# Two-layer transformer: cross and self attention, feed-forward and mixture-of-experts blocks

A Trainium2 kernel in raw Bass, and a series of changes to it. Each change is traced through the code, then its result is given.

The kernel runs four attentions (`cross0`, `self0`, `self1`, `cross1`), each with a projection stage, a loop over 16 heads, and the norms, feed-forward and expert blocks around them. Every engine has its own instruction stream in one `nc.Block()`, and named semaphores such as `_probs`, `_batches` and `ctx_turned` order the streams against each other. In a head, Tensor writes scores to PSUM banks with `pass_b`, Scalar turns them into `probs` slots with `Exp`, and Tensor's `values` multiplies batches of slots into `ACC_BANK`. The slots form a ring across heads, so Scalar waits on `_batches` before it overwrites a slot. For `cross0` the context is also transposed bank by bank through PSUM banks 6 and 7 into `ctxT`, with Vector copying the even banks and Scalar the odd ones.

## The inputs

The reference program's inputs, by name, type and shape:

~~~text
x: float32 [1, 1024, 128]
ctx_1024: float32 [1, 6404, 128]
mask_BxS2_bk0: bool [1, 6404]
L0_xattn_Wq: float32 [128, 128]
L0_xattn_Wkv: float32 [128, 256]
L0_xattn_Wproj: float32 [128, 128]
L0_xattn_bproj: float32 [128]
L0_ffn_Wq: float32 [128, 128]
L0_ffn_Wk: float32 [128, 128]
L0_ffn_Wv: float32 [128, 128]
L0_ffn_Wo: float32 [128, 128]
L0_ffn_g1: float32 [128]
L0_ffn_b1: float32 [128]
L0_ffn_g2: float32 [128]
L0_ffn_b2: float32 [128]
L0_ffn_Wg: float32 [128, 8]
L0_ffn_W1: float32 [8, 128, 64]
L0_ffn_W2: float32 [8, 64, 128]
L1_xattn_Wq1: float32 [16, 128, 8]
L1_xattn_Wk1: float32 [16, 128, 8]
L1_xattn_Wv1: float32 [16, 128, 8]
L1_xattn_bv1: float32 [16, 8]
L1_xattn_Wq2: float32 [16, 128, 8]
L1_xattn_Wk2: float32 [16, 128, 8]
L1_xattn_Wv2: float32 [16, 128, 8]
L1_xattn_bv2: float32 [16, 8]
L1_xattn_g1: float32 [128]
L1_xattn_be1: float32 [128]
L1_xattn_g2: float32 [128]
L1_xattn_be2: float32 [128]
L1_xattn_g3: float32 [128]
L1_xattn_be3: float32 [128]
L1_xattn_Wf1: float32 [128, 512]
L1_xattn_bf1: float32 [512]
L1_xattn_Wf2: float32 [512, 128]
L1_xattn_bf2: float32 [128]
L1_ffn_router: float32 [128, 8]
L1_ffn_experts_gate: float32 [8, 128, 64]
L1_ffn_experts_up: float32 [8, 128, 64]
L1_ffn_experts_down: float32 [8, 64, 128]
L1_ffn_shared_gate: float32 [128, 128]
L1_ffn_shared_up: float32 [128, 128]
L1_ffn_shared_down: float32 [128, 128]
~~~

## The kernel

This version passes the check below. Parts that the changes do not touch are left out, as marked.

~~~python
from contextlib import ExitStack
import concourse.bass as bass
from concourse import mybir
F32 = mybir.dt.float32
BF16 = mybir.dt.bfloat16
U8 = mybir.dt.uint8
U32 = mybir.dt.uint32
ALU = mybir.AluOpType
ACT = mybir.ActivationFunctionType
AX_X = mybir.AxisListType.X
P = 128
N = 1024
NT = N // P
D = 128
H = 16
E = D // H
BANK = 512
HALVES = N // BANK
TERMS = 6
ROW_MAX = TERMS * E
ROW_MASK = ROW_MAX + 3
BIG = 2.0 ** 127
EPS = 1e-5
NX = 8
DX = 64
CX = NX * DX // P
DMA = 16
VCOLS = 16
def ceil_div(a, b):
    return -(-a // b)
class Attention:
    pass
def attention_plan(name, keys, causal, masked, b_banks, p_slots):
    a = Attention()
    a.name, a.keys, a.causal, a.masked = name, keys, causal, masked
    a.b_banks, a.p_slots = b_banks, p_slots
    a.key_tiles = ceil_div(keys, P)
    wide = 2 * BANK
    if causal:
        a.max_units = [(qt, 0, (qt + 1) * P) for qt in range(NT)]
    else:
        a.max_units = [(qt, k0, min(wide, keys - k0)) for qt in range(NT) for k0 in range(0, keys, wide)]
    a.segments = len(a.max_units) // NT
    a.ring_uses = len(a.max_units) + 1
    a.units = []
    for kt in range(a.key_tiles):
        for half in range(HALVES):
            low = kt * P - half * BANK if causal else 0
            if low < BANK:
                a.units.append((kt, half, 0 if kt < 2 else max(0, low)))
    nb = len(a.units)
    a.batches = [list(range(u, u + 4 if u + 8 <= nb else nb)) for u in range(0, nb - 3, 4)]
    a.batch_of = {u: b for b, units in enumerate(a.batches) for u in units}
    lag = 3
    a.batch_at = [b[-1] + lag for b in a.batches]
    a.batch_at[0] = a.batch_at[1]
    a.tail = [b for b, at in enumerate(a.batch_at) if at >= nb]
    a.evacuate_at = max(a.batch_at[b] - nb for b in a.tail) + 1
    assert (2 * nb) % b_banks == 0 and (2 * nb) % p_slots == 0
    first, last = ceil_div(nb, 12), (nb * 84) // 100
    total = sum(n for _, _, n in a.max_units)
    a.max_at, seen = [], 0
    for _, _, n in a.max_units:
        a.max_at.append(first + (last - first) * seen // total)
        seen += n
    a.turn_at = min(nb - 1, last + max(1, nb // 24))
    return a
def transformer(nc, io, out):
    cross0 = attention_plan("cross0", 6404, causal=False, masked=True, b_banks=3, p_slots=12)
    self0 = attention_plan("self0", N, causal=False, masked=False, b_banks=2, p_slots=16)
    self1 = attention_plan("self1", N, causal=True, masked=False, b_banks=3, p_slots=12)
    cross1 = attention_plan("cross1", 6404, causal=False, masked=False, b_banks=3, p_slots=12)
    attentions = [cross0, self0, self1, cross1]
    S = cross0.keys
    KT = cross0.key_tiles
    FULL = S // P
    REST = S - FULL * P
    with ExitStack() as ctx:
        def sb(name, shape, dt=F32):
            return ctx.enter_context(nc.sbuf_tensor(name, shape, dt))
        def dram(name, shape, dt):
            return nc.dram_tensor(name, shape, dt, kind="Internal").ap()
        sems = {}
        def sem(name):
            if name not in sems:
                sems[name] = ctx.enter_context(nc.semaphore(name))
            return sems[name]
        ps = ctx.enter_context(nc.psum_tensor("ps", [P, 8, BANK], F32))
        A_BANK, B_BANK, ACC_BANK = 0, 4, 7
# ... lines 90 to 94 left out
        by_key = sb("by_key", [P, KT, D])
        ctxT = sb("ctxT", [P, S])
        k_stage = sb("k_stage", [P, 2, S], BF16)
        q_stage = sb("q_stage", [P, 2, N], BF16)
# ... lines 99 to 103 left out
        den_parts = scratch[:, 4 * BANK:8 * BANK].rearrange("p (g q) -> p g q", g=4)
        maxima = sb("maxima", [P, NT, cross0.segments])
        neg_max = sb("neg_max", [P, NT])
        max_rest = sb("max_rest", [P, NT])
# ... lines 108 to 141 left out
        W = {}
        loads = []
        def weight(name, shape, source):
            W[name] = sb("w_" + name, shape)
            loads.append((W[name][:], source))
        def row_weight(name, source):
            weight(name, [P, D], source.partition_broadcast(P))
# ... lines 149 to 155 left out
        weight("v_self0", [P, D], io["L0_ffn_Wv"])
        weight("o_self0", [P, D], io["L0_ffn_Wo"])
        for n in ("g1", "b1", "g2", "b2"):
            row_weight("m_" + n, io["L0_ffn_" + n])
        weight("gate0", [P, NX], io["L0_ffn_Wg"])
        weight("up0", [P, NX, DX], io["L0_ffn_W1"].rearrange("e d h -> d e h"))
        weight("down0", [P, CX, D], io["L0_ffn_W2"].rearrange("(c a) h d -> (a h) c d", a=P // DX))
        for n, a in (("1", "self1"), ("2", "cross1")):
            for m in "qkv":
                weight(f"{m}_{a}", [P, H, E], io[f"L1_xattn_W{m}{n}"].rearrange("h d e -> d h e"))
            row_weight("v_bias_" + a, io["L1_xattn_bv" + n].rearrange("h e -> (h e)"))
        for n in ("g1", "be1", "g2", "be2", "g3", "be3"):
            row_weight("d_" + n, io["L1_xattn_" + n])
        weight("f1", [P, 4 * D], io["L1_xattn_Wf1"])
        weight("f1_bias", [P, 4], io["L1_xattn_bf1"].rearrange("(c p) -> p c", p=P))
        weight("f2", [P, 4, D], io["L1_xattn_Wf2"].rearrange("(c p) d -> p c d", p=P))
        row_weight("f2_bias", io["L1_xattn_bf2"])
        weight("router", [P, NX], io["L1_ffn_router"])
        weight("xgate", [P, NX, DX], io["L1_ffn_experts_gate"].rearrange("e d h -> d e h"))
        weight("xup", [P, NX, DX], io["L1_ffn_experts_up"].rearrange("e d h -> d e h"))
        weight("xdown", [P, CX, D], io["L1_ffn_experts_down"].rearrange("(c a) h d -> (a h) c d", a=P // DX))
        weight("sgate", [P, D], io["L1_ffn_shared_gate"])
        weight("sup", [P, D], io["L1_ffn_shared_up"])
        weight("sdown", [P, D], io["L1_ffn_shared_down"])
        def flat(w):
            return w[:] if len(w.shape) == 2 else w[:].rearrange("p a b -> p (a b)")
        for a in attentions:
            a.k_dram = dram("k_" + a.name, [3, P, a.keys], BF16)
            a.q_dram = dram("q_" + a.name, [H, TERMS * E, N], BF16)
            a.o_dram = dram("o_" + a.name, [4, 2, P, BANK], F32)
            a.q_jobs = HALVES
            a.jobs = [("q", c * BANK, BANK) for c in range(HALVES)]
            a.jobs += [("k", c, min(BANK, a.keys - c)) for c in range(0, a.keys, BANK)]
            a.v_banks = [(t, min(4, a.key_tiles - t)) for t in range(0, a.key_tiles, 4)]
        def size(a, kt):
            return min(P, a.keys - kt * P)
        block = ctx.enter_context(nc.Block())
        def head_phases(eng, phase):
            phase(-1, 1, True, False, False)
            phase(0, 0, True, True, False)
            with eng.Fori(0, (H - 2) // 2) as pair:
                phase(pair * 2 + 1, 1, True, True, True)
                phase(pair * 2 + 2, 0, True, True, True)
            phase(H - 1, (H - 1) % 2, False, True, True)
        @block.sync
        def _(sp):
            x_dram = io["x"].rearrange("a (t p) d -> p (a t) d", p=P)
            ctx_dram = io["ctx_1024"].rearrange("a s d -> (a s) d")
            sp.dma_start(x[:], x_dram).then_inc(sem("x_in"), DMA)
            for dst, src in loads[:n_first]:
                sp.dma_start(dst, src).then_inc(sem("first_weights_in"), DMA)
            for t in range(0, FULL, 4):
                n = min(4, FULL - t)
                sp.dma_start(by_key[:, t:t + n, :],
                             ctx_dram[t * P:(t + n) * P, :].rearrange("(t p) d -> p t d", p=P)
                             ).then_inc(sem(f"ctx_in{t // 4}"), DMA)
            sp.dma_start(by_key[0:REST, FULL, :], ctx_dram[FULL * P:S, :]).then_inc(sem("ctx_rest_in"), DMA)
            def load_mask_row():
                sp.wait_ge(sem("stages_cleared"), 2)
                sp.wait_ge(sem("drop_row_ready"), 1)
                for b in range(2):
                    sp.dma_start(k_stage[ROW_MASK:ROW_MASK + 1, b, :], drop_row).then_inc(sem("rows_in"), DMA)
                for b in range(2):
                    sp.dma_start(q_stage[ROW_MASK:ROW_MASK + 1, b, :], ones_row[:]).then_inc(sem("rows_in"), DMA)
                sp.wait_ge(sem("rows_in"), 4 * DMA)
            def clear_mask_row():
                for b in range(2):
                    sp.dma_start(q_stage[ROW_MASK:ROW_MASK + 1, b, :], zeros_row[0:1, :]).then_inc(sem("rows_in"), DMA)
                sp.wait_ge(sem("rows_in"), 6 * DMA)
            def store_parts(a):
                for i, (kind, c0, n) in enumerate(a.jobs):
                    sp.wait_ge(sem(a.name + "_part3"), i + 1)
                    src = parts[:, i % 2]
# ... lines 229 to 231 left out
                    else:
                        for term, part in enumerate((0, 0, 0, 1, 1, 2)):
                            sp.dma_start(a.q_dram[:, term * E:(term + 1) * E, c0:c0 + n],
                                         src[:, part, 0:n]).then_inc(sem(a.name + f"_stored{i % 2}"), DMA)
                for par in range(2):
                    n = sum(1 if kind == "k" else TERMS for i, (kind, _, _) in enumerate(a.jobs) if i % 2 == par)
                    sp.wait_ge(sem(a.name + f"_stored{par}"), DMA * n)
            def attention(a):
                nb = len(a.units)
                def stage(h, par):
                    done = sem(a.name + "_staged")
                    rows = bass.ds(h * E, E)
                    sp.dma_start(k_stage[0:3 * E, par, 0:a.keys], a.k_dram[0:3, rows, :]).then_inc(done, DMA)
                    sp.dma_start(k_stage[3 * E:5 * E, par, 0:a.keys], a.k_dram[0:2, rows, :]).then_inc(done, DMA)
                    sp.dma_start(k_stage[5 * E:6 * E, par, 0:a.keys], a.k_dram[0, rows, :]).then_inc(done, DMA)
                    sp.dma_start(q_stage[0:ROW_MAX, par, :], a.q_dram[h]).then_inc(done, DMA)
                    sp.dma_start(q_stage[ROW_MAX:ROW_MASK, par, :], zeros_row[:]).then_inc(done, DMA)
                def put_maxima(h, par):
                    sp.wait_ge(sem(a.name + "_max_read"), (h + 1) * a.ring_uses)
                    sp.dma_start(q_stage[ROW_MAX:ROW_MASK, par, :].rearrange("a (t q) -> a t q", t=NT),
                                 max_rows[:]).then_inc(sem(a.name + "_max_in"), DMA)
                def store_out(h):
                    sp.wait_ge(sem(a.name + "_acc_copied"), h + 1)
                    for g in range(4):
                        sp.dma_start(a.o_dram[g, :, bass.ds(h * E, E), :],
                                     acc_out[32 * g:32 * g + VCOLS, :]).then_inc(sem(a.name + "_acc_free"), DMA)
                def phase(h, par, has_a, has_b, tail):
                    if has_a:
                        if tail:
                            sp.wait_ge(sem(a.name + "_scores"), h * nb)
                        stage(h + 1, 1 - par)
                    if tail:
                        store_out(h - 1)
                    if has_a:
                        put_maxima(h + 1, 1 - par)
# ... lines 267 to 271 left out
            load_mask_row()
            store_parts(cross0)
            for dst, src in loads[n_first:]:
                sp.dma_start(dst, src, allow_slow_non_contiguous=True).then_inc(sem("weights_in"), DMA)
            attention(cross0)
            clear_mask_row()
            for a in attentions[1:]:
# ... lines 279 to 284 left out
        def _(pool):
            chain = [0]
            def link(ins):
                chain[0] += 1
                ins.then_inc(sem("pool_chain"), 1)
                pool.wait_ge(sem("pool_chain"), chain[0])
# ... lines 291 to 311 left out
            def split(a):
                for i, (kind, c0, n) in enumerate(a.jobs):
                    b = i % 2
                    pool.wait_ge(sem(a.name + "_part1"), i + 1)
                    if i >= 2:
                        pool.wait_ge(sem(a.name + "_part3"), i - 1)
                    nc.gpsimd.tensor_tensor(rest[:, b, 0:n], whole[:, b, 0:n], parts[:, b, 0, 0:n],
                                            ALU.subtract).then_inc(sem(a.name + "_rest"), 1)
            def stage_values(a):
                nav = len(a.batches)
                def stage(h, par):
                    src = by_key[:, :, bass.ds(h * E, E)]
                    full = a.keys // P
                    nc.gpsimd.tensor_copy(v_stage[:, par, 0:full, 0:E],
                                          src[:, 0:full, :]).then_inc(sem(a.name + "_v_staged"), 1)
                    left = a.keys - full * P
                    if left:
                        nc.gpsimd.tensor_copy(v_stage[0:left, par, full, 0:E],
                                              src[0:left, full, :]).then_inc(sem(a.name + "_v_staged"), 1)
                pool.wait_ge(sem(a.name + "_v_ready"), len(a.v_banks))
                stage(0, 0)
                stage(1, 1)
                with pool.Fori(0, (H - 2) // 2) as pair:
                    for par in range(2):
                        h = pair * 2 + 2 + par
                        pool.wait_ge(sem(a.name + "_batches"), (h - 1) * nav)
                        stage(h, par)
            pool.wait_ge(sem("v_cleared"), 1)
# ... lines 340 to 343 left out
        def _(act):
            chain = [0]
            count = {"ln": 0, "turn": 0}
            def link(ins):
                chain[0] += 1
                ins.then_inc(sem("act_chain"), 1)
                act.wait_ge(sem("act_chain"), chain[0])
            def layer_norm():
                count["ln"] += 1
                act.wait_ge(sem("ln_variance"), count["ln"])
                nc.scalar.activation(std[:], var_eps[:], ACT.Sqrt).then_inc(sem("ln_std"), 1)
            def turned():
                count["turn"] += 1
                act.wait_ge(sem("turn_psum0"), count["turn"])
                nc.scalar.activation(xT[:, 0:BANK], ps[:, 6, :], ACT.Copy).then_inc(sem("turn_out"), 1)
            def evacuate_ctx(i):
                t, n = cross0.v_banks[i]
                act.wait_ge(sem("ctx_turned"), i + 1)
                w = min(S, (t + n) * P) - t * P
                nc.scalar.activation(ctxT[:, t * P:t * P + w], ps[:, 6 + i % 2, 0:w],
                                     ACT.Copy).then_inc(sem("ctxT_odd"), 1)
            def split(a):
                jobs = a.jobs
                for i in range(len(jobs) + 1):
                    if a is cross0 and i % 2 == 1 and i < len(a.v_banks):
                        evacuate_ctx(i)
                    if i < len(jobs):
                        kind, c0, n = jobs[i]
                        b = i % 2
                        act.wait_ge(sem(a.name + "_whole"), i + 1)
                        if i >= 2:
                            done = sum(1 if k == "k" else TERMS for j, (k, _, _) in enumerate(jobs[:i - 1]) if j % 2 == b)
                            act.wait_ge(sem(a.name + f"_stored{b}"), DMA * done)
                        nc.scalar.activation(parts[:, b, 0, 0:n], whole[:, b, 0:n],
                                             ACT.Copy).then_inc(sem(a.name + "_part1"), 1)
                    if i >= 1:
                        kind, c0, n = jobs[i - 1]
                        b = (i - 1) % 2
                        act.wait_ge(sem(a.name + "_rest"), i)
                        nc.scalar.activation(parts[:, b, 1, 0:n], rest[:, b, 0:n],
                                             ACT.Copy).then_inc(sem(a.name + "_part2"), 1)
            def attention(a):
                nb, nav, done = len(a.units), len(a.batches), sem(a.name + "_probs")
                def evacuate(h):
                    act.wait_ge(sem(a.name + "_batches"), (h + 1) * nav)
                    act.wait_ge(sem(a.name + "_acc_free"), (h + 1) * 4 * DMA)
                    nc.scalar.activation(acc_out[:], ps[:, ACC_BANK, :],
                                         ACT.Copy).then_inc(sem(a.name + "_acc_copied"), 1)
                def phase(h, par, has_a, has_b, tail):
                    if not has_b:
                        return
                    for u, (kt, half, low) in enumerate(a.units):
                        m = size(a, kt)
                        slot = (par * nb + u) % a.p_slots
                        bank = B_BANK + (par * nb + u) % a.b_banks
                        act.wait_ge(sem(a.name + "_scores"), h * nb + u + 1)
                        if u >= a.p_slots:
                            if (u - a.p_slots) % 4 == 0:
                                act.wait_ge(sem(a.name + "_batches"), h * nav + a.batch_of[u - a.p_slots] + 1)
                        elif tail:
                            old = nb + u - a.p_slots
                            if old % 4 == 0 or u == 0:
                                act.wait_ge(sem(a.name + "_batches"), (h - 1) * nav + a.batch_of[old] + 1)
                        nc.scalar.activation(probs[0:m, slot, low:BANK], ps[0:m, bank, low:BANK], ACT.Exp,
                                             scale=float(E) ** -0.5).then_inc(done, 1)
                        if tail and u == a.evacuate_at:
                            evacuate(h - 1)
                head_phases(act, phase)
                evacuate(H - 1)
            layer_norm()
            turned()
            for a in attentions:
                if a is self0 or a is cross1:
                    layer_norm()
                if a is self0 or a is self1:
                    layer_norm()
                if a is not cross0:
                    turned()
                split(a)
                attention(a)
                if a is self0:
                    layer_norm()
                    turned()
                    act.wait_ge(sem("moe0_gap"), 1)
                    nc.scalar.activation(top_w[:, 1, :], top_w[:, 0, :], ACT.Exp).then_inc(sem("moe0_exp"), 1)
                    for u in range(CX * HALVES):
                        act.wait_ge(sem("moe0_up"), u + 1)
                        if u >= 2:
                            act.wait_ge(sem("moe0_hidden"), u - 1)
                        nc.scalar.activation(gated[:, u % 2, 0, :], ps[:, 3 * (u % 2), :],
                                             ACT.Relu).then_inc(sem("moe0_relu"), 1)
                if a is cross1:
                    layer_norm()
                    turned()
                    for u in range(4 * HALVES):
                        c, half = u // HALVES, u % HALVES
                        act.wait_ge(sem("ffn_up"), u + 1)
                        nc.scalar.activation(hidden[:, c, half * BANK:(half + 1) * BANK], ps[:, u % 4, :], ACT.Relu,
                                             bias=W["f1_bias"][:, c:c + 1]).then_inc(sem("ffn_hidden"), 1)
                    layer_norm()
                    layer_norm()
                    turned()
                    act.wait_ge(sem("moe1_shift"), 1)
                    nc.scalar.activation(logits[:], shifted[:], ACT.Exp).then_inc(sem("moe1_exp"), 1)
                    for u in range((CX + 1) * HALVES):
                        act.wait_ge(sem("moe1_up"), u + 1)
                        if u >= 2:
                            act.wait_ge(sem("moe1_hidden"), u - 1)
                        nc.scalar.activation(gated[:, u % 2, 0, :], ps[:, 3 * (u % 2), :],
                                             ACT.Silu).then_inc(sem("moe1_silu"), 1)
        @block.vector
        def _(dve):
            chain = [0]
            count = {"ln": 0, "turn": 0}
            def link(ins):
                chain[0] += 1
                ins.then_inc(sem("dve_chain"), 1)
                dve.wait_ge(sem("dve_chain"), chain[0])
            def tt(out_, a, b, op):
                return nc.vector.tensor_tensor(out_, a, b, op)
            def layer_norm(dst, src, gain=None, bias=None):
                count["ln"] += 1
                for t in range(NT):
                    last = nc.vector.bn_stats(stats[:, t, :], src[:, t, :])
                link(last)
                for t in range(NT):
                    last = nc.vector.bn_aggr(mean_var[:, t, :], stats[:, t, :])
                link(last)
                nc.vector.tensor_scalar(var_eps[:], mean_var[:, :, 1], EPS, None,
                                        ALU.add).then_inc(sem("ln_variance"), 1)
                dve.wait_ge(sem("ln_std"), count["ln"])
                link(nc.vector.reciprocal(rstd[:], std[:]))
                for t in range(NT):
                    last = nc.vector.tensor_scalar(dst[:, t, :], src[:, t, :], mean_var[:, t, 0:1], rstd[:, t:t + 1],
                                                   ALU.subtract, ALU.mult)
                if gain is not None:
                    link(last)
                    link(tt(dst[:], dst[:], W[gain][:].unsqueeze(1).to_broadcast([P, NT, D]), ALU.mult))
                    last = tt(dst[:], dst[:], W[bias][:].unsqueeze(1).to_broadcast([P, NT, D]), ALU.add)
                last.then_inc(sem("ln_out"), 1)
                dve.wait_ge(sem("ln_out"), count["ln"])
            def turned():
                count["turn"] += 1
                dve.wait_ge(sem("turn_psum1"), count["turn"])
                nc.vector.tensor_copy(xT[:, BANK:N], ps[:, 7, :]).then_inc(sem("turn_out"), 1)
            def split(a):
                jobs = a.jobs
                def third(i):
                    _, _, n = jobs[i]
                    dve.wait_ge(sem(a.name + "_part2"), i + 1)
                    tt(parts[:, i % 2, 2, 0:n], rest[:, i % 2, 0:n], parts[:, i % 2, 1, 0:n],
                       ALU.subtract).then_inc(sem(a.name + "_part3"), 1)
                def values(i):
                    t, n = a.v_banks[i]
                    last_is_short = (t + n) * P > a.keys
                    dve.wait_ge(sem(a.name + "_v_psum"), i + 1)
                    src = ps[:, 3 + i % 3, 0:n * D].rearrange("p (t d) -> p t d", t=n)
# ... lines 501 to 511 left out
                    last.then_inc(sem(a.name + "_v_ready"), 1)
                nv, nj = len(a.v_banks), len(jobs)
                for i in range(max(nj + 2, nv)):
                    if a is cross0 and i % 2 == 0 and i < nv:
                        evacuate_ctx(i)
                    if i < nj:
# ... lines 518 to 522 left out
                        dst, src = whole[:, i % 2, 0:n], ps[:, i % 3, 0:n]
                        if kind == "k" and a.masked:
                            ins = tt(dst, src, keep[:, c0:c0 + n], ALU.mult)
                        else:
                            ins = nc.vector.tensor_copy(dst, src)
                        ins.then_inc(sem(a.name + "_whole"), 1)
                    if 2 <= i < nj + 2:
                        third(i - 2)
                    if i < nv and a is not cross0:
                        values(i)
                    if a is cross0 and 3 <= i < nv + 3:
                        values(i - 3)
                if a is cross0:
                    for i in range(max(nj + 2, nv) - 3, nv):
                        values(i)
            def evacuate_ctx(i):
                t, n = cross0.v_banks[i]
                w = min(S, (t + n) * P) - t * P
                dve.wait_ge(sem("ctx_turned"), i + 1)
                nc.vector.tensor_copy(ctxT[:, t * P:t * P + w], ps[:, 6 + i % 2, 0:w]).then_inc(sem("ctxT_even"), 1)
            def attention(a):
                uses, step = a.ring_uses, sem(a.name + "_max_step")
                STEPS = 5
                def phase(h_now, par_now, has_a, has_b, tail):
                    if not has_a:
                        return
                    h, par = h_now + 1, 1 - par_now
                    for u, (qt, k0, n) in enumerate(a.max_units):
                        b = (par * uses + u) % 2
                        dve.wait_ge(sem(a.name + "_max_scores"), h * uses + u + 1)
                        nc.vector.tensor_reduce(maxima[:, qt, u % a.segments:u % a.segments + 1],
                                                ps[:, A_BANK + 2 * b:A_BANK + 2 * b + 2, :].rearrange(
                                                    "p a b -> p (a b)")[:, 0:n],
                                                AX_X, ALU.max).then_inc(sem(a.name + "_max_read"), 1)
                    dve.wait_ge(sem(a.name + "_max_read"), h * uses + len(a.max_units))
                    def linked(k, ins):
                        ins.then_inc(step, 1)
                        dve.wait_ge(step, h * STEPS + k)
                    linked(1, nc.vector.tensor_reduce(neg_max[:], maxima[:, :, 0:a.segments], AX_X, ALU.max,
                                                      negate=True))
                    linked(2, nc.vector.tensor_copy(max_parts[:, 0, :], neg_max[:]))
                    linked(3, tt(max_rest[:], neg_max[:], max_parts[:, 0, :], ALU.subtract))
                    linked(4, nc.vector.tensor_copy(max_parts[:, 1, :], max_rest[:]))
                    tt(max_parts[:, 2, :], max_rest[:], max_parts[:, 1, :], ALU.subtract).then_inc(step, 1)
                    b = (par * uses + uses - 1) % 2
                    dve.wait_ge(sem(a.name + "_max_scores"), (h + 1) * uses)
                    if has_b:
                        dve.wait_ge(sem(a.name + "_max_in"), h * DMA)
                    nc.vector.tensor_copy(max_rows[:], ps[0:3 * NT, A_BANK + 2 * b, 0:P // 2].bitcast(BF16)
                                          ).then_inc(sem(a.name + "_max_read"), 1)
# ... lines 573 to 580 left out
            def add_result(name, dst, other, bias=None):
                for b in range(2):
                    dve.wait_ge(sem(name), b + 1)
                    ins = tt(dst[:, 4 * b:4 * b + 4, :], ps[:, 6 + b, :].rearrange("p (t d) -> p t d", t=4),
                             other[:, 4 * b:4 * b + 4, :], ALU.add)
                link(ins)
                if bias is not None:
                    link(tt(dst[:], dst[:], W[bias][:].unsqueeze(1).to_broadcast([P, NT, D]), ALU.add))
# ... lines 589 to 600 left out
            def weigh(w0, w1):
                tt(chosen[:, 0], chosen[:, 0], w0.unsqueeze(2).to_broadcast([P, NT, NX]), ALU.mult)
                link(tt(chosen[:, 1], chosen[:, 1], w1.unsqueeze(2).to_broadcast([P, NT, NX]), ALU.mult))
                tt(coef[:], chosen[:, 0], chosen[:, 1], ALU.add).then_inc(sem("coef_ready"), 1)
            def coef_turned(k):
                for b in range(2):
                    dve.wait_ge(sem("coef_psum"), 2 * k + b + 1)
                    nc.vector.tensor_copy(coefT[:, b * BANK:(b + 1) * BANK],
                                          ps[0:NX, 6 + b, :]).then_inc(sem("coefT_ready"), 1)
            nc.vector.memset(ps[:, ACC_BANK, :], 0.0).then_inc(sem("acc_cleared"), 1)
            for i, a in reversed(list(enumerate(attentions))):
                nc.vector.memset(acc_out[:, i * P:(i + 1) * P], 0.0).then_inc(sem(a.name + "_acc_free"), 4 * DMA)
            nc.vector.memset(ones_row[:], 1.0)
# ... lines 614 to 624 left out
            nc.vector.memset(v_stage[:], 1.0).then_inc(sem("v_cleared"), 1)
            split(cross0)
            attention(cross0)
            add_result("cross0_result", x, x, "o_bias")
            layer_norm(z, x)
# ... lines 630 to 699 left out
        def _(pe):
            count = {"turn": 0}
            def mm(out_, lhsT, rhs, start=True, stop=True):
                return nc.tensor.matmul(out_, lhsT, rhs, start=start, stop=stop)
# ... lines 704 to 711 left out
            def project(a, w_q, w_k, w_v, kT, before=None):
                nj, nv = len(a.jobs), len(a.v_banks)
                for i in range(max(nj, nv)):
                    if before:
# ... lines 716 to 722 left out
                    if i < nv:
                        t, n = a.v_banks[i]
                        if i >= 3:
                            pe.wait_ge(sem(a.name + "_v_ready"), i - 2)
# ... lines 727 to 730 left out
            def attention(a):
                nb, uses, nav = len(a.units), a.ring_uses, len(a.batches)
                last_unit = {}
                for u, (kt, half, low) in enumerate(a.units):
                    last_unit[(kt % 2, half)] = u
                def pass_a(h, par, u, early):
# ... lines 737 to 743 left out
                    for c in range(0, n, BANK):
                        w = min(BANK, n - c)
                        diag = a.causal and c + w == n
                        last = mm(ps[:, A_BANK + 2 * b + c // BANK, 0:w], q, k_stage[:, par, k0 + c:k0 + c + w],
                                  stop=not diag)
# ... lines 749 to 752 left out
                def turn_maxima(h, par):
                    b = (par * uses + uses - 1) % 2
                    pe.wait_ge(sem(a.name + "_max_step"), (h + 1) * 5)
                    pe.wait_ge(sem(a.name + "_max_read"), (h + 1) * uses - 2)
                    nc.tensor.transpose(ps[0:3 * NT, A_BANK + 2 * b, 0:P // 2].bitcast(BF16),
                                        max_parts[:].rearrange("p a t -> p (a t)"),
                                        ident_b[:]).then_inc(sem(a.name + "_max_scores"), 1)
                def pass_b(h, par, u, early):
                    kt, half, low = a.units[u]
                    m = size(a, kt)
                    bank = B_BANK + (par * nb + u) % a.b_banks
                    if u == 0:
                        pe.wait_ge(sem(a.name + "_max_in"), (h + 1) * DMA)
                    if not (early and u < a.b_banks):
                        pe.wait_ge(sem(a.name + "_probs"), h * nb + u + 1 - a.b_banks)
                    diag = a.causal and kt // 4 == half
                    last = mm(ps[0:m, bank, low:BANK], k_stage[:, par, kt * P:kt * P + m],
                              q_stage[:, par, half * BANK + low:(half + 1) * BANK], stop=not diag)
# ... lines 771 to 775 left out
                def values(h, par, b):
                    units = a.batches[b]
                    pe.wait_ge(sem(a.name + "_probs"), h * nb + units[-1] + 1)
                    if b == 0:
                        pe.wait_ge(sem(a.name + "_v_staged"), (h + 1) * (1 if a.keys % P == 0 else 2))
                        if not (isinstance(h, int) and h == 0):
                            pe.wait_ge(sem(a.name + "_acc_copied"), h)
                    for u in units:
# ... lines 784 to 786 left out
                        last = mm(ps[32 * g:32 * g + VCOLS, ACC_BANK, low:BANK], v_stage[0:m, par, kt, :],
                                  probs[0:m, (par * nb + u) % a.p_slots, low:BANK],
                                  start=kt < 2, stop=u == last_unit[(kt % 2, half)])
                    last.then_inc(sem(a.name + "_batches"), 1)
                def phase(h, par, has_a, has_b, tail):
                    if not has_b:
                        for u in range(len(a.max_units)):
                            pass_a(h + 1, 1 - par, u, True)
                        turn_maxima(h + 1, 1 - par)
                        return
                    for u in range(nb):
                        pass_b(h, par, u, not tail)
                        if tail:
                            for b in a.tail:
                                if a.batch_at[b] - nb == u:
                                    values(h - 1, 1 - par, b)
                        for b in range(nav):
                            if a.batch_at[b] == u:
                                values(h, par, b)
                        if has_a:
                            for v, at in enumerate(a.max_at):
                                if at == u:
                                    pass_a(h + 1, 1 - par, v, False)
                            if a.turn_at == u:
                                turn_maxima(h + 1, 1 - par)
# ... lines 812 to 814 left out
            def out_tiles(name, pairs):
                for b in range(2):
                    for t in range(4 * b, 4 * b + 4):
                        for i, (lhs, rhs) in enumerate(pairs):
                            last = mm(ps[:, 6 + b, (t % 4) * D:(t % 4 + 1) * D], lhs[:, t * P:(t + 1) * P], rhs,
                                      start=i == 0, stop=i == len(pairs) - 1)
                    last.then_inc(sem(name), 1)
            def turn_back(name):
                for b in range(2):
                    for t in range(4):
                        last = nc.tensor.transpose(ps[:, 6 + b, t * P:(t + 1) * P],
                                                   attT[:, (4 * b + t) * P:(4 * b + t + 1) * P], ident[:])
                    last.then_inc(sem(name), 1)
            def gate(w):
                for t in range(NT):
                    last = mm(ps[:, 5, t * NX:(t + 1) * NX], xT[:, t * P:(t + 1) * P], w)
                last.then_inc(sem("gate_logits"), 1)
            def turn_coef(k):
                pe.wait_ge(sem("coef_ready"), k + 1)
                for b in range(2):
                    for t in range(4):
                        last = nc.tensor.transpose(ps[0:NX, 6 + b, t * P:(t + 1) * P], coef[:, 4 * b + t, :], ident[:])
                    last.then_inc(sem("coef_psum"), 1)
                pe.wait_ge(sem("coefT_ready"), 2 * (k + 1))
# ... lines 839 to 842 left out
            def turn_context(i):
                t, n = cross0.v_banks[i]
                if i >= 2:
                    pe.wait_ge(sem("ctxT_odd" if i % 2 else "ctxT_even"), i // 2)
                for j in range(n):
                    m = size(cross0, t + j)
                    if (t + j) % 4 == 0 and m == P:
                        pe.wait_ge(sem(f"ctx_in{(t + j) // 4}"), DMA)
                    if m < P:
                        pe.wait_ge(sem("ctx_rest_in"), DMA)
                    last = nc.tensor.transpose(ps[:, 6 + i % 2, j * P:j * P + m], by_key[0:m, t + j, :],
                                               ident[0:m, 0:m])
                last.then_inc(sem("ctx_turned"), 1)
            def context_first(i):
                for b in ([0, 1] if i == 0 else [i + 1]):
                    if b < len(cross0.v_banks):
                        turn_context(b)
            def cross0_before(i):
                context_first(i)
                need = min(i, len(cross0.v_banks) - 1)
                pe.wait_ge(sem("ctxT_even"), need // 2 + 1)
                if need >= 1:
                    pe.wait_ge(sem("ctxT_odd"), (need + 1) // 2)
            kv = W["kv_cross0"]
            project(cross0, W["q_cross0"][:], kv[:, 0:D], kv[:, D:2 * D], ctxT, before=cross0_before)
            pe.wait_ge(sem("rows_in"), 4 * DMA)
            attention(cross0)
            pe.wait_ge(sem("attended"), 1)
            pe.wait_ge(sem("weights_in"), DMA * (len(loads) - n_first))
# ... lines 872 to 897 left out
            turn(z, 6)
            project(cross1, flat(W["q_cross1"]), flat(W["k_cross1"]), flat(W["v_cross1"]), ctxT)
            attention(cross1)
            pe.wait_ge(sem("attended"), 4)
# ... lines 902 to 910 left out
            out_tiles("ffn_result", [(hidden[:, c, :], W["f2"][:, c, :]) for c in range(4)])
            turn(z, 9)
            gate(W["router"][:])
            turn_coef(1)
            for u in range((CX + 1) * HALVES):
                c, half = u // HALVES, u % HALVES
                if u >= 2:
                    pe.wait_ge(sem("moe1_hidden"), u - 1)
                cols = slice(half * BANK, (half + 1) * BANK)
                first = 3 * (u % 2)
                if c < CX:
                    mm(ps[:, first + 2, :], spread[:, c, :], coefT[:, cols])
                    w_up, w_gate = (flat(W[n])[:, c * P:(c + 1) * P] for n in ("xup", "xgate"))
                else:
                    w_up, w_gate = W["sup"][:], W["sgate"][:]
                mm(ps[:, first + 1, :], w_up, xT[:, cols])
                mm(ps[:, first, :], w_gate, xT[:, cols]).then_inc(sem("moe1_up"), 1)
            pe.wait_ge(sem("moe1_hidden"), (CX + 1) * HALVES)
            out_tiles("moe1_result", [(hidden[:, c, :], W["xdown"][:, c, :]) for c in range(CX)]
                      + [(hidden[:, CX, :], W["sdown"][:])])
_INS = ['x', 'ctx_1024', 'mask_BxS2_bk0', 'L0_xattn_Wq', 'L0_xattn_Wkv', 'L0_xattn_Wproj', 'L0_xattn_bproj',
        'L0_ffn_Wq', 'L0_ffn_Wk', 'L0_ffn_Wv', 'L0_ffn_Wo', 'L0_ffn_g1', 'L0_ffn_b1', 'L0_ffn_g2', 'L0_ffn_b2',
        'L0_ffn_Wg', 'L0_ffn_W1', 'L0_ffn_W2', 'L1_xattn_Wq1', 'L1_xattn_Wk1', 'L1_xattn_Wv1', 'L1_xattn_bv1',
        'L1_xattn_Wq2', 'L1_xattn_Wk2', 'L1_xattn_Wv2', 'L1_xattn_bv2', 'L1_xattn_g1', 'L1_xattn_be1',
        'L1_xattn_g2', 'L1_xattn_be2', 'L1_xattn_g3', 'L1_xattn_be3', 'L1_xattn_Wf1', 'L1_xattn_bf1',
        'L1_xattn_Wf2', 'L1_xattn_bf2', 'L1_ffn_router', 'L1_ffn_experts_gate', 'L1_ffn_experts_up',
        'L1_ffn_experts_down', 'L1_ffn_shared_gate', 'L1_ffn_shared_up', 'L1_ffn_shared_down']
def kernel(**inputs):
    import numpy as _np
    import concourse.bacc as _bacc
    from concourse import mybir as _mybir
    from concourse.bass_utils import run_bass_kernel_spmd as _run
    nc = _bacc.Bacc("TRN2", target_bir_lowering=False, num_devices=1)
    arrays, io = {}, {}
    for name in _INS:
        a = _np.ascontiguousarray(inputs[name])
        arrays[f"in_{name}_dram"] = a
        io[name] = nc.dram_tensor(f"in_{name}_dram", a.shape, _mybir.dt.from_np(a.dtype), kind="ExternalInput").ap()
    out = nc.dram_tensor("out_0_dram", (1, N, D), F32, kind="ExternalOutput").ap()
    transformer(nc, io, out)
    r = _run(nc, [arrays], core_ids=[0])
    return r.results[0]["out_0_dram"]
~~~

## The check

Each version is built for the chip and then run in the instruction-level simulator with its race detector on. The run must end, and the outputs must be finite and agree with the reference within bounds. A version can fail by a data race (a PSUM bank conflict among them), a semaphore race, a deadlock, NaN or inf, wrong values, a read of memory that it has not written, or a refusal by the build. The simulator fills memory that was never written with NaN and refuses most reads of bytes that still belong to an earlier tile.

## Change 1, to the kernel above

~~~diff
--- before.py
+++ after.py
@@ -1,4 +1,5 @@
 from contextlib import ExitStack
+from types import SimpleNamespace
 import concourse.bass as bass
 from concourse import mybir
 F32 = mybir.dt.float32
@@ -28,12 +29,8 @@
 VCOLS = 16
 def ceil_div(a, b):
     return -(-a // b)
-class Attention:
-    pass
 def attention_plan(name, keys, causal, masked, b_banks, p_slots):
-    a = Attention()
-    a.name, a.keys, a.causal, a.masked = name, keys, causal, masked
-    a.b_banks, a.p_slots = b_banks, p_slots
+    a = SimpleNamespace(name=name, keys=keys, causal=causal, masked=masked, b_banks=b_banks, p_slots=p_slots)
     a.key_tiles = ceil_div(keys, P)
     wide = 2 * BANK
     if causal:
@@ -189,6 +186,7 @@
             a.v_banks = [(t, min(4, a.key_tiles - t)) for t in range(0, a.key_tiles, 4)]
         def size(a, kt):
             return min(P, a.keys - kt * P)
+        LN, TURN = 0, 0
         block = ctx.enter_context(nc.Block())
         def head_phases(eng, phase):
             phase(-1, 1, True, False, False)
@@ -403,7 +401,7 @@
                         elif tail:
                             old = nb + u - a.p_slots
                             if old % 4 == 0 or u == 0:
-                                act.wait_ge(sem(a.name + "_batches"), (h - 1) * nav + a.batch_of[old] + 1)
+                                act.wait_ge(sem(a.name + "_batches"), (h - 1) * nav + old // 4 + 1)
                         nc.scalar.activation(probs[0:m, slot, low:BANK], ps[0:m, bank, low:BANK], ACT.Exp,
                                              scale=float(E) ** -0.5).then_inc(done, 1)
                         if tail and u == a.evacuate_at:
@@ -944,6 +942,8 @@
     arrays, io = {}, {}
     for name in _INS:
         a = _np.ascontiguousarray(inputs[name])
+        if a.dtype == _np.bool_:
+            a = a.view(_np.uint8)
         arrays[f"in_{name}_dram"] = a
         io[name] = nc.dram_tensor(f"in_{name}_dram", a.shape, _mybir.dt.from_np(a.dtype), kind="ExternalInput").ap()
     out = nc.dram_tensor("out_0_dram", (1, N, D), F32, kind="ExternalOutput").ap()
~~~

The change replaces the `Attention` class with `SimpleNamespace`, adds unused `LN, TURN`, indexes the tail wait on `_batches` by `old // 4` instead of `a.batch_of[old]`, and views bool inputs as uint8. Two things are to be checked: whether every `old // 4` target covers the slot's last reader and is reachable before Scalar must proceed, and whether plans as `SimpleNamespace` objects support every use of `attentions`.

`cross0` and `cross1` have 51 key tiles, so `nb` is 102 and `a.batches` holds 25 batches, the last being units 96 to 101. With `p_slots=12`, units 0 to 11 reuse the slots of the previous head's units 90 to 101. The waits fall at u = 0, 2, 6 and 10, where `old // 4 + 1` is 23, 24, 25 and 26. Counts 23 to 25 stand for batches 22, 23 and 24, which read units 90 to 101 among them, so every slot is covered.

The 26 means batch 0 of head h. Tensor issues it in its step 10: `pass_b` there needs `_probs` at h·102 + 8, and `values` needs h·102 + 4, `_v_staged` at (h + 1)·2, for which Pool waits for `_batches` at no more than (h - 1)·25, and `_acc_copied` at h, which Scalar posts after u = 3. Scalar has ten units behind it, so the count arrives. `self0` and `self1` have batches of four only, and both indices agree.

In the printed lines the plans are used through attribute reads, later assignments such as `a.k_dram`, iteration over `attentions` and tests like `a is cross0`. A `SimpleNamespace` gives all of these. Viewing a bool array as uint8 keeps its shape and bytes, and the declaration takes shape and dtype from the viewed array.

Verdict: it passes the check.

Result: the version passed the check.

## Change 2, on top of change 1

~~~diff
--- before.py
+++ after.py
@@ -401,7 +401,7 @@
                         elif tail:
                             old = nb + u - a.p_slots
                             if old % 4 == 0 or u == 0:
-                                act.wait_ge(sem(a.name + "_batches"), (h - 1) * nav + old // 4 + 1)
+                                act.wait_ge(sem(a.name + "_batches"), (h - 1) * nav + a.batch_of[old] + 1)
                         nc.scalar.activation(probs[0:m, slot, low:BANK], ps[0:m, bank, low:BANK], ACT.Exp,
                                              scale=float(E) ** -0.5).then_inc(done, 1)
                         if tail and u == a.evacuate_at:
~~~

The change computes the Scalar engine's tail wait on `_batches` from `a.batch_of[old]` instead of `old // 4`, leaving the rest as it was. Two things are to be checked: whether the units with `old % 4 == 0` or `u == 0` cover every reused `probs` slot when the last batch exceeds four units, and whether Tensor can post each awaited batch without needing the blocked `_probs` increment.

For `cross0` and `cross1`, `a.batches` ends with units 96 to 101, six units in batch 24. Scalar's units 0 to 11 overwrite the slots of old units 90 to 101. It waits at u = 0 for count 23, at u = 2 for 24, at u = 6 for 25, and at u = 10 for 25 again. Old 90 and 91 belong to batch 22, 92 to 95 to batch 23, and 96 to 101 to batch 24. Units 1, 3 to 5 and 7 to 11 therefore follow a wait that already covers their reader, the two extra units included.

`a.batch_at` puts batches 22 and 23 at steps 94 and 98 of the head before, so those counts need no `_probs` increment of head h. Batch 24 is at 104, which is step 2 of head h. `pass_b` there waits for `_probs` at h·102 + 3 - 3, and `values(h - 1, 1 - par, b)` for (h - 1)·102 + 102. Both equal h·102, which the previous head's units supply in full. Tensor posts count h·25 without any exponent that Scalar is holding back.

Verdict: it passes the check.

Result: the version passed the check.

## Change 3, on top of change 2

~~~diff
--- before.py
+++ after.py
@@ -410,6 +410,12 @@
                 evacuate(H - 1)
             layer_norm()
             turned()
+            for i, (t, n) in enumerate(cross0.v_banks):
+                if i % 2 == 1:
+                    act.wait_ge(sem("ctx_turned"), i + 1)
+                    w = min(S, (t + n) * P) - t * P
+                    nc.scalar.activation(ctxT[:, t * P:t * P + w], ps[:, 6 + i % 2, 0:w],
+                                         ACT.Copy).then_inc(sem("ctxT_odd"), 1)
             for a in attentions:
                 if a is self0 or a is cross1:
                     layer_norm()
~~~

The change adds a Scalar loop before the attentions that copies every odd context bank from `ps` to `ctxT`, while `split(cross0)` keeps its own `evacuate_ctx` calls. Two things are to be checked: whether `ctx_turned` can reach each awaited count before `split(cross0)` posts any `_part1` or `_part2`, and whether each `ctxT_odd` count still means that its bank was copied before `turn_context` overwrites it.

`cross0.v_banks` has 13 banks, so the added loop waits for `ctx_turned` at 2, 4, 6 and on to 12. Tensor raises it in `turn_context`: `cross0_before(0)` turns banks 0 and 1, and each later step i turns bank i + 1. Steps 0 to 3 bring the count to 5. Step 3 then reaches `pe.wait_ge(sem(a.name + "_v_ready"), i - 2)`, which needs 1. Vector posts that in `values(0)` at its i = 3, behind `third(0)` at i = 2, which waits for `_part2` at 1. Scalar posts `_part1` and `_part2` only in `split(cross0)`, after the added loop; Pool's `_rest` needs `_part1` too. Scalar waits for 6 at bank 5, and bank 5 is turned in Tensor's step 4. The circle is closed.

Inside the added loop each `ctxT_odd` increment follows one copy, so banks 1 and 3 are released correctly. A second fault lies beyond it: `split(cross0)` would call `evacuate_ctx(1)` again, when `ps[:, 7, :]` holds a later bank. Scalar never leaves the loop, so the hang is met first.

Verdict: it deadlocks.

Result: the version deadlocked.

~~~text
DeadlockException: Deadlock detected!
simulate(): machine quiescent with 31 timeline(s) still parked — deadlock:
  core 0 I-1115: parked on SemWait { wait: SyncWait { sync_type: semaphore, id: 192, ant_name: Some("ctx_turned"), wait_mode: sem_ge_imm, wait_value: Some(6), wait_reg: None }, receive_overhead_ns: 8 }
  core 0 I-1117: parked on DeviceAcquire { device: Engine { engine: Activation, component: WAIT_STAGE }, role: OTHER, parts: DeviceParts { mask: 65535, mode: 0 } }
  core 0 I-1119: parked on DeviceAcquire { device: Engine { engine: Activation, component: WAIT_STAGE }, role: OTHER, parts: DeviceParts { mask: 65535, mode: 0 } }
  core 0 I-1121: parked on DeviceAcquire { device: Engine { engine: Activation, component: WAIT_STAGE }, role: OTHER, parts: DeviceParts { mask: 65535, mode: 0 } }
[cut]
~~~
